# A change to a kernel

A Trainium2 kernel in raw Bass. Each change is traced through the code before it is run; then its result is given, and at the end why.

## The inputs

From the reference program:

~~~python
kernel_name = 'mk_gnn_resnorm_d4_gnn_r8_03eb74'
~~~

The reference program's inputs, by name, type and shape:

~~~text
x: float32 [1250, 1024]
src: int32 [21250]
dst: int32 [21250]
edge_type_8: int32 [21250]
L0_gnn_W: float32 [1024, 1024]
L0_gnn_b: float32 [1024]
L1_gnn_W_self0: float32 [1024, 1024]
L1_gnn_W_neigh0: float32 [1024, 1024]
L1_gnn_b0: float32 [1024]
L1_gnn_W_self1: float32 [1024, 1024]
L1_gnn_W_neigh1: float32 [1024, 1024]
L1_gnn_b1: float32 [1024]
L2_gnn_rms_w: float32 [1024]
L2_gnn_W_down: float32 [1024, 256]
L2_gnn_Wl: float32 [256, 256]
L2_gnn_Wr: float32 [256, 256]
L2_gnn_att: float32 [4, 64]
L2_gnn_W_up: float32 [256, 1024]
L3_gnn_weight: float32 [8, 1024, 1024]
L3_gnn_root: float32 [1024, 1024]
L3_gnn_bias: float32 [1024]
L3_gnn_w_gate: float32 [2048, 1024]
L3_gnn_b_gate: float32 [1024]
~~~

## The kernel

This version passes the check below. Parts that the changes do not touch are left out, as marked.

~~~python
from contextlib import ExitStack
import concourse.bass as bass
from concourse import mybir
F32 = mybir.dt.float32
F32R = mybir.dt.float32r
F16 = mybir.dt.float16
I32 = mybir.dt.int32
U16 = mybir.dt.uint16
ALU = mybir.AluOpType
ACT = mybir.ActivationFunctionType
AX = mybir.AxisListType
N = 1250
D = 1024
NT = 10
EP = 128
ET = 167
E_LAST = 41
NREL = 8
ROWS = [128] * 9 + [98]
CH = [(0, 418), (418, 416), (834, 416)]
TPAD = 1280
LN_EPS = 1e-5
RMS_EPS = 1e-6
NEG = -3.0e38
XS = 1024.0
WHOLE = 1.5 * 2.0 ** 23
KB = 1024
# ... lines 28 to 34 stand in the diff
YS = 56.0
BH = 2 * NBR
NS, NU = 16, 4
NSLAB = 12
X_LOADS = [("x", 7), *(("w", k) for k in range(8)), *(("x", p) for p in range(6, -1, -1))]
HS = 1024 * YS
NMX = 48
FOLD = [range(4 * n - 4, 4 * n) if 0 < n < 3 else range(8 + 104 * (n - 3) // 14, 8 + 104 * (n - 2) // 14) if 2 < n < 17 else range(0)
        for n in range(20)]
ONE_HOT = [range(0, E_LAST), range(E_LAST, 85), range(85, 129), range(129, ET)]
TALL = [NT] * BH
def behind(t):
    return min(max(int((t - 6) / (4.3 * NB)), 0), LAST_B)
SPLIT_SLAB = [behind(0 if q < NS else 31 + 52 * ((q - NS) // 8) + 3.25 * ((q - NS) % 8 + 1)) for q in range(16 * NBR)]
COUNTED = [range(t, min(t + 14, ET)) for t in range(0, ET, 14)]
GROUPS, GT = 51, 4
TILES = GROUPS * GT
NPAD = TILES * 128
FAR = 1 << 20
SOON = 112
NGB, NUB, NYB, NOH, NZX, NLW = 6, 5, 3, 4, 3, 4
LATE_SET = (0, 0, 0, 0, 1, 0)
BESIDE_BUILD = {3: 0, 4: 1, 5: 2, 6: 3}
AHEAD = 3
BESIDE = [[] for _ in range(GROUPS)]
for n in range(AHEAD, 30):
    BESIDE[44 * (n - AHEAD) // 27].append((3 + n // NT, n % NT))
BEFORE = [(3 + n // NT, n % NT) for n in range(AHEAD)]
# ... lines 63 to 66 left out
class Signal:
    counted = False
    def __init__(self, h, step=1):
        self.h, self.step, self.n, self.at, self.total = h, step, 0, {}, 0
    def tick(self, *key):
        self.n += self.step
        self.at[key] = self.n
        return self.h, self.step
    def __call__(self, *key):
        return self.h, self.at[key] if Signal.counted else self.at.get(key, 0)
    def now(self):
        return self.h, self.n
class Banks:
# ... lines 80 to 84 left out
    def take(self, *key, n=8, b=None):
# ... lines 86 to 88 left out
        self.of[key], self.former[key], self.holds[b] = b, self.holds[b], key
        return self.tiles[b]
    def empty(self, *key):
        return self.out[self.former[key]] if Signal.counted else self.out[None]
    def at(self, *key):
        return self.tiles[self.of.get(key, 0)]
    def taken_out(self, signal, *key):
        h, step = signal.tick("bank", *key)
        self.out[key] = signal.now()
# ... lines 98 to 101 left out
    def wait_ge(self, h, v):
        if v > self.seen.get(h, 0):
            self.seen[h] = v
            self.e.wait_ge(h, v)
class Rehearsal:
# ... lines 107 to 109 left out
    affine_select = iota = tensor_copy = tensor_tensor = tensor_scalar = scalar_tensor_tensor = tensor_reduce = op
# ... lines 111 to 113 left out
def dedupe_groups(t0, n):
    return [list(range(g, min(g + 4, t0 + n))) for g in range(t0, t0 + n, 4)]
SPANS = [(0, 6), (6, 17), *((t0, min(t0 + 17, ET)) for t0 in range(17, ET, 17))]
SPAN_OF = [span for span in SPANS for t in range(*span)]
DUP0 = [[(ts, slice(t0, t1) if ts[-1] == t1 - 1 else None) for ts in dedupe_groups(t0, t1 - t0)] for t0, t1 in SPANS]
SPANS_FIRST = len(SPANS) - 3
def program(nc, x, xt, src, dst, ety, w0, b0, ws0, wn0, bb0, ws1, wn1, bb1, rmsw, wdown, wl, wr, att, wup, wupt,
            wslab, wroot, bias, wgx, wgu, bgate, out):
    ctx = ExitStack()
    with ctx:
        def at(name, shape, dt, kb):
            return nc.alloc_sbuf_tensor_at(name, shape, dt, offset=BASE + int(kb * KB))
        def dram(name, shape, dt=F32):
            return nc.dram_tensor(name, shape, dt, kind="Internal").ap()
        T0 = [dram(f"T0_{i}", (TPAD, N), U16) for i in range(3)]
        CT = dram("CT", (128, 80))
        PT = dram("PT", (NPAD, 4), I32)
        GI = dram("GI", (1, GROUPS), I32)
        OH = dram("OH", (GROUPS, 128, GT, 128), F16)
        YD = dram("YD", (NREL * N, D))
        X3 = dram("X3", (N, D))
        ZX = dram("ZX", (N, D))
        EM = dram("EM", (TPAD, N * 4))
        X1 = dram("X1", (N, D))
        X2 = dram("X2", (N, D))
        HD = dram("HD", (N, D))
        ZD = dram("ZD", (N, D))
        BD = dram("BD", (N + 1, N))
        XL = dram("XL", (N, 256))
        XR = dram("XR", (N, 256))
        UD = dram("UD", (NBR, N, D))
        VD = dram("VD", (NBR, 2, 128, D))
        signals = []
        def steps(name):
            s = Signal(ctx.enter_context(nc.semaphore(name)))
            signals.append(s)
            return s
        def landed(name):
            s = Signal(ctx.enter_context(nc.semaphore(name)), 16)
# ... lines 153 to 159 stand in the diff
        ct_in, pt_put, cg_in = ([landed(f"{n}{i}") for i in range(2)] for n in ("ct_in", "pt_put", "cg_in"))
        recs_in, oh_out = landed("recs_in"), [landed(f"oh_out{i}") for i in range(2)]
        oh_in, rows_y = [landed(f"oh_in{i}") for i in range(NOH)], [landed(f"rows_y{i}") for i in range(NGB)]
        slab_in, bd_out = [landed(f"slab_in{i}") for i in range(NSLAB // 3)], landed("bd_out")
        x_in, x1_out = [landed(f"x_in{i}") for i in range(NX)], [landed(f"x1_out{i}") for i in range(NX)]
        w_in, t_out = [landed(f"w_in{i}") for i in range(2)], [landed(f"t_out{i}") for i in range(5)]
        t_in, h_in = [landed(f"t_in{i}") for i in range(5)], [landed(f"h_in{i}") for i in range(NL)]
        z_in, x2_out = [landed(f"z_in{i}") for i in range(NZ)], [landed(f"x2_out{i}") for i in range(NZ)]
        rf_in, vf_out = [landed(f"rf_in{i}") for i in range(6)], [landed(f"vf_out{i}") for i in range(3)]
        up_in = landed("up_in")
        ww_in = [[landed(f"ww_in{layer}{i}") for i in range(2)] for layer in range(2)]
        wd_in, wlr_in, xl_out, ed_out = landed("wd_in"), landed("wlr_in"), landed("xl_out"), landed("ed_out")
        slab_w, u_out = [landed(f"slab_w{i}") for i in range(6)], [landed(f"u_out{i}") for i in range(NU)]
        u_in, v_in = [landed(f"u_in{i}") for i in range(NUB)], [landed(f"v_in{i}") for i in range(2)]
        y_out, x3_out = [landed(f"y_out{i}") for i in range(NYB)], [landed(f"x3_out{i}") for i in range(2)]
        rows_in, em_put = [landed(f"rows_in{i}") for i in range(NG)], landed("em_put")
        dg_in = landed("dg_in")
        em_in = [landed(f"em_in{i}") for i in range(3)]
        wu_in, x2_in, bg_in = landed("wu_in"), landed("x2_in"), landed("bg_in")
        sx_in = landed("sx_in")
        late_in, zx_out = [landed(f"late_in{i}") for i in range(NLW)], [landed(f"zx_out{i}") for i in range(NZX)]
        xr_in = [landed(f"xr_in{i}") for i in range(3)]
        zx_in, out_put = [landed(f"zx_in{i}") for i in range(3)], [landed(f"out_put{i}") for i in range(3)]
        psum = Banks([ctx.enter_context(nc.psum_tensor(f"ps{i}", [128, 512], F32)) for i in range(8)], P.h)
        ident = at("ident", [128, 128], F32, 0)
        lmask = at("lmask", [128, 128], F32, 0.5)
        zero_w = at("zero_w", [128, N], F32, 200.46875)
        zero_c = zero_w[:, 0:N // 2].bitcast(U16)
        bc = at("bc", [128, D], F32, 3)
        ei = at("ei", [EP, 3, ET], I32, 7)
# ... lines 190 to 194 left out
        ef = at("ef", [EP, 3, ET], F32, 11.75)
        key = at("key", [EP, 2, ET], F32, 13.75)
# ... lines 197 to 262 left out
        zt = [at(f"zt{i}", [128, D], F32, kb) for i, kb in enumerate((3, 11.75, O + 128, O + 132))]
# ... lines 264 to 269 left out
        wm = [at(f"wm{layer}", [128, 16], F32, kb) for layer, kb in enumerate((19.4375, 17.0625))]
# ... lines 271 to 275 left out
        lt = [at(f"lt{i}", [128, D], F32, O + kb) for i, kb in enumerate((103.5, 107.5, 163.5, 167.5))]
        zl = [at(f"zl{i}", [128, D], F32, kb) for i, kb in enumerate(
# ... lines 278 to 292 left out
        ue = [at(f"ue{i}", [128, 512], F32, kb) for i, kb in enumerate((1, 3, 5, O + 168.25))]
# ... lines 294 to 300 left out
        smx = at("smx", [128, NREL + 1], F32, 16.9375)
# ... lines 302 to 332 left out
        total = at("total", [128, NT * D], F32, O)
        sums = [total[:, 512 * j:NT * D] for j in range(2)]
        which = [at(f"which{i}", [128, GT, 128], F16, 1 + i) for i in range(2)]
# ... lines 336 to 343 left out
        on = [at(f"on{i}", [128, D], F32, O + 136 + 4 * i) for i in range(3)]
# ... lines 345 to 355 left out
        def tensor(pe):
            w = Waits(pe)
            psum.start()
            def sum_of(ap, pairs):
                for q, (l, r) in enumerate(pairs):
# ... lines 361 to 366 left out
            def equal_keys(n, ts, room=5):
                ps = psum.take("eq", n, ts[0], n=room)
                w.wait_ge(*V("key"))
                w.wait_ge(*G("const"))
                w.wait_ge(*psum.empty("eq", n, ts[0]))
                for m, t in enumerate(ts):
# ... lines 373 to 376 left out
            def degrees(c):
# ... lines 378 to 381 left out
                for m, t in enumerate(ONE_HOT[c]):
# ... lines 383 to 386 left out
            def counts(c):
# ... lines 388 to 391 left out
                for m, t in enumerate(COUNTED[c]):
                    i = pe.matmul(psum.at("ct")[:, 0:80], cell_a[:, m, :], cell_b[:, m, :], start=(t == 0), stop=(t == ET - 1))
                i.then_inc(*P.tick("ct", c))
            def project(n):
# ... lines 396 to 400 left out
                w.wait_ge(*paced[m % 2]("load", m))
                w.wait_ge(*paced[(m - 1) % 2]("load", m - 1))
# ... lines 403 to 422 left out
            for groups in DUP0[:SPANS_FIRST]:
                for ts, _ in groups:
# ... lines 425 to 429 left out
            for n in range(20):
                project(n)
                if n < 3:
                    for ts, _ in DUP0[SPANS_FIRST + n]:
# ... lines 434 to 452 left out
            def first_layer(i, j, k):
                r = ROWS[i]
                ps = psum.at("z", i, j)
                for q, y in enumerate((yhi, ylo)):
# ... lines 457 to 498 left out
            for d in TURN_D:
# ... lines 500 to 503 left out
                for g in range(3):
                    ps = psum.take("am", d, g)
                    w.wait_ge(*psum.empty("am", d, g))
                    turn(ps, [(ps[0:ROWS[k], 128 * m:128 * m + r], bp[0:r, d, 128 * k:128 * k + ROWS[k]].bitcast(F32),
                               ident[0:r, 0:r]) for m, k in enumerate(groups_of(g))]).then_inc(*P.tick("am", d, g))
# ... lines 509 to 518 left out
            for layer in range(2):
                for q in range(4):
# ... lines 521 to 539 left out
                    if layer == 0 and q == 1:
# ... lines 541 to 543 left out
                        pe.matmul(ps[:, 0:NBR], smx[0:NBR, NREL:].broadcast_to([NBR, 128]), ident[0:NBR, 0:NBR], start=True,
# ... lines 545 to 624 left out
            for g, (i, h) in enumerate(heads):
                r, s = ROWS[i], (4 * i + h) % 6
                w.wait_ge(*A("exp", i, h))
                for k0 in range(3):
                    ps = psum.take("pt", i, h, k0, n=6)
                    w.wait_ge(*psum.empty("pt", i, h, k0))
                    turn(ps, [(ps[0:ROWS[k], 128 * m:128 * m + r], pb[s][0:r, 128 * k:128 * k + ROWS[k]], ident[0:r, 0:r])
                              for m, k in enumerate(groups_of(k0))]).then_inc(*P.tick("pt", i, h, k0))
# ... lines 633 to 703 left out
            pe.matmul(ps[:, 0:3], smx[0:3, NREL:].broadcast_to([3, 128]), ident[0:3, 0:3], start=True,
# ... lines 705 to 758 left out
                if i + 1 < NT:
                    turn_u(i + 1)
                gate(i)
        def rsqrt(dve, w, y, v, t, *key):
            w.wait_ge(*A("sqrt", *key))
            dve.reciprocal(y, y).then_inc(*V.tick())
            w.wait_ge(*V.now())
            dve.tensor_tensor(t, v, y, ALU.mult).then_inc(*V.tick())
            w.wait_ge(*V.now())
            dve.tensor_tensor(t, t, y, ALU.mult).then_inc(*V.tick())
            w.wait_ge(*V.now())
            dve.tensor_scalar(out=t, in0=t, scalar1=-0.5, scalar2=1.5, op0=ALU.mult, op1=ALU.add).then_inc(*V.tick())
            w.wait_ge(*V.now())
            dve.tensor_tensor(y, y, t, ALU.mult).then_inc(*V.tick("rsqrt", *key))
        def rstd(dve, w, stage, i0, i1):
            w.wait_ge(*V.now())
            dve.tensor_scalar(out=vpe[:, i0:i1], in0=mvb[:, i0:i1, 1], scalar1=LN_EPS, scalar2=None,
                              op0=ALU.add).then_inc(*V.tick("vpe", stage, i0))
            rsqrt(dve, w, rsd[:, i0:i1], vpe[:, i0:i1], nmr[:, i0:i1], stage, i0)
            w.wait_ge(*V.now())
            s = V.tick(stage, i0)
            for i in range(i0, i1):
                V.at[stage, i] = V.n
            dve.scalar_tensor_tensor(out=nmr[:, i0:i1], in0=mvb[:, i0:i1, 0], scalar=-1.0, in1=rsd[:, i0:i1],
                                     op0=ALU.mult, op1=ALU.mult).then_inc(*s)
        def vector(dve):
            w = Waits(dve)
            def aggregate(i, n):
# ... lines 787 to 795 stand in the diff
            dve.tensor_copy(step[:, :], step_i[:, :]).then_inc(*V.tick())
            dve.tensor_scalar(out=nodes16[:, :], in0=ident[:, :], scalar1=float(N), scalar2=None, op0=ALU.mult).then_inc(*V.tick())
            dve.tensor_scalar(out=wmask[:, :], in0=lmask[:, :], scalar1=256.0, scalar2=1.0, op0=ALU.mult, op1=ALU.add).then_inc(
                *V.tick())
            w.wait_ge(*G("ef"))
            dve.tensor_copy(ends16[:, :, :], ef[:, 0:2, :]).then_inc(*V.tick())
            dve.scalar_tensor_tensor(out=key[:, 0, :], in0=ef[:, 1, :], scalar=float(N), in1=ef[:, 0, :],
                                     op0=ALU.mult, op1=ALU.add).then_inc(*V.tick("key"))
            eq_turn = [0]
            def equal_keys(n, ts, s):
                w.wait_ge(*P("eq", n, ts[0]))
                w.wait_ge(*V("key"))
                ps = psum.at("eq", n, ts[0])
                for m, t in enumerate(ts):
                    pv, j = ps[0:EP, EP * m:EP * m + EP], eq_turn[0] % 4
                    eq_turn[0] += 1
                    w.wait_ge(V.h, max(V.n - 3, 0))
                    done = psum.taken_out(V, "eq", n, ts[0]) if t == ts[-1] else V.tick()
                    dve.scalar_tensor_tensor(out=eqj[:, j, :], in0=pv, scalar=key[:, n, t:t + 1], in1=wmask[0:EP, 0:EP],
                                             op0=ALU.is_equal, op1=ALU.mult, accum_out=cnt[:, n, t:t + 1]).then_inc(*done)
                if s is None:
                    return
                w.wait_ge(*V.now())
                dve.tensor_scalar(out=dup[:, n, s], in0=cnt[:, n, s], scalar1=255.5, scalar2=None, op0=ALU.is_ge).then_inc(*V.tick())
                dve.tensor_scalar(out=ef[:, n, s], in0=key[:, n, s], scalar1=trash[0:EP, n:n + 1], scalar2=-1.0,
                                  op0=ALU.subtract, op1=ALU.mult).then_inc(*V.tick())
                w.wait_ge(*V.now())
                dve.tensor_tensor(ef[:, n, s], ef[:, n, s], dup[:, n, s], ALU.mult).then_inc(*V.tick())
                w.wait_ge(*V.now())
                dve.tensor_copy(times[:, s], cnt[:, n, s]).then_inc(*V.tick())
                dve.tensor_tensor(adr[:, n, s], ef[:, n, s], key[:, n, s], ALU.add).then_inc(*V.tick("adr", n, ts[-1]))
            def project(n):
                i, j = n // 2, n % 2
                r, c = ROWS[i], slice(512 * j, 512 * j + 512)
                w.wait_ge(*P("y", n))
                w.wait_ge(*b_in("b0"))
                dve.tensor_tensor(yraw[0:r, i, c], psum.at("y", n)[0:r, :], bc[0:r, c], ALU.add).then_inc(
                    *psum.taken_out(V, "y", n))
            def low_fold(q):
                w.wait_ge(*A("rf", q))
                dve.tensor_tensor(sf[q % 6][:, 1, :], rf[q % 6][:, :], sf[q % 6][:, 0, :].bitcast(F32), ALU.subtract).then_inc(
                    *V.tick())
                dve.tensor_reduce(out=wmx[:, q:q + 1], in_=rf[q % 6][:, :], axis=AX.X, op=ALU.max,
                                  apply_absolute_value=True).then_inc(*V.tick("sf", q))
            def whole(to, by):
                w.wait_ge(*V.now())
                dve.tensor_scalar(out=to, in0=to, scalar1=1.0 / by, scalar2=None, op0=ALU.mult).then_inc(*V.tick())
                w.wait_ge(*V.now())
                dve.tensor_scalar(out=to, in0=to, scalar1=WHOLE, scalar2=None, op0=ALU.add).then_inc(*V.tick())
                w.wait_ge(*V.now())
                dve.tensor_scalar(out=to, in0=to, scalar1=WHOLE, scalar2=None, op0=ALU.subtract).then_inc(*V.tick())
# ... lines 847 to 852 stand in the diff
                dve.tensor_scalar(out=at_, in0=at_, scalar1=10239.0, scalar2=None, op0=ALU.min).then_inc(*V.tick())
                dve.tensor_copy(wide[:, :], wide_i[:, :]).then_inc(*V.tick())
                w.wait_ge(*V.now())
                dve.tensor_copy(adr[:, 1, :], at_).then_inc(*V.tick("cells"))
                dve.tensor_scalar(out=key[:, 1, :], in0=at_, scalar1=-39.5, scalar2=None, op0=ALU.add).then_inc(*V.tick())
                whole(key[:, 1, :], 80.0)
                dve.scalar_tensor_tensor(out=cnt[:, 1, :], in0=key[:, 1, :], scalar=-80.0, in1=at_, op0=ALU.mult,
                                         op1=ALU.add).then_inc(*V.tick())
            def cell_hot(c):
                t0, n = COUNTED[c][0], len(COUNTED[c])
                if c == 0:
                    w.wait_ge(*t0_fill0("t0"))
                    w.wait_ge(*paced[0]("t0", 1))
                    w.wait_ge(*paced[1]("t0", 2))
                    w.wait_ge(*bd_out())
                else:
                    w.wait_ge(*P("ct", c - 1))
                w.wait_ge(*V.now())
                for to, v, width in ((cell_a, key, 128), (cell_b, cnt, 80)):
                    dve.tensor_tensor(to[:, 0:n, :], v[:, 1, t0:t0 + n, None].broadcast_to([EP, n, width]),
                                      wide[:, None, 0:width].broadcast_to([EP, n, width]), ALU.is_equal).then_inc(
                        *V.tick("cells", c))
            def one_over_counts():
                w.wait_ge(*P("ct", len(COUNTED) - 1))
                dve.tensor_scalar(out=shares[:, :], in0=psum.at("ct")[:, 0:80], scalar1=1.0, scalar2=None, op0=ALU.max).then_inc(
                    *psum.taken_out(V, "ct"))
                w.wait_ge(*V.now())
                dve.reciprocal(shares[:, :], shares[:, :]).then_inc(*V.tick("shares"))
            def sources():
# ... lines 882 to 885 left out
                dve.tensor_copy(sab[:, 0, :], ei[:, 0, :]).then_inc(*V.tick())
                w.wait_ge(*V.now())
                dve.tensor_scalar(out=sab[:, 1, :], in0=sab[:, 0, :], scalar1=-15.5, scalar2=1.0 / 32.0, op0=ALU.add,
                                  op1=ALU.mult).then_inc(*V.tick())
                w.wait_ge(*V.now())
                dve.tensor_scalar(out=sab[:, 1, :], in0=sab[:, 1, :], scalar1=WHOLE, scalar2=None, op0=ALU.add).then_inc(
                    *V.tick())
                w.wait_ge(*V.now())
                dve.tensor_scalar(out=sab[:, 1, :], in0=sab[:, 1, :], scalar1=WHOLE, scalar2=None, op0=ALU.subtract).then_inc(
                    *V.tick())
                w.wait_ge(*V.now())
                dve.scalar_tensor_tensor(out=sab[:, 0, :], in0=sab[:, 1, :], scalar=-32.0, in1=sab[:, 0, :], op0=ALU.mult,
                                         op1=ALU.add).then_inc(*V.tick())
            def one_hot(c):
                t0, n = ONE_HOT[c][0], len(ONE_HOT[c])
                if c > 0:
                    w.wait_ge(*P("degs", c - 1))
                w.wait_ge(*V.now())
                for to, m, width in ((oha, 1, 40), (ohb, 0, 32)):
                    dve.tensor_tensor(to[:, 0:n, :], sab[:, m, t0:t0 + n, None].broadcast_to([EP, n, width]),
                                      step[:, None, 0:width].broadcast_to([EP, n, width]), ALU.is_equal).then_inc(
                        *V.tick("oh", c))
            def largest_piece(layer, j):
                w.wait_ge(*ww_in[layer][j % 2](j))
                dve.tensor_reduce(out=wm[layer][:, j:j + 1], in_=ww_[layer][j % 2][:, :, :], axis=AX.XY, op=ALU.max,
                                  apply_absolute_value=True).then_inc(*V.tick("wm", layer, j))
            def largest_of(layer):
# ... lines 913 to 921 stand in the diff
                              op0=ALU.mult).then_inc(*psum.taken_out(V, "wmean"))
            w.wait_ge(*V.now())
            dve.tensor_tensor(upt[:, :, :], upt[:, :, :], wmean[:, None, :].broadcast_to([128, 8, 256]),
                              ALU.subtract).then_inc(*V.tick("upt"))
            cells()
            def low_y(i):
                r = ROWS[i]
                for j in range(2):
                    c = slice(512 * j, 512 * j + 512)
                    w.wait_ge(*A("yhi", i, j))
                    dve.scalar_tensor_tensor(out=ylo[0:r, i, c], in0=yraw[0:r, i, c], scalar=dis[0:r, i:i + 1],
                                             in1=yhi[0:r, i, c].bitcast(F32), op0=ALU.mult,
                                             op1=ALU.subtract).then_inc(*V.tick("y", i, j))
            def add_slabs(k):
                r, s0, s1 = ROWS[k], slab[3 * k % NSLAB], slab[(3 * k + 1) % NSLAB]
                w.wait_ge(*slab_in[k % (NSLAB // 3)](k))
                dve.tensor_tensor(s0[0:r, :], s0[0:r, :], s1[0:r, :], ALU.add).then_inc(*V.tick("slab1", k))
            def whole_slab(k):
                r, s0, s2 = ROWS[k], slab[3 * k % NSLAB], slab[(3 * k + 2) % NSLAB]
                w.wait_ge(*V("slab1", k))
                if k == 1:
                    w.wait_ge(*P("fold", 2 * NFR - 1, 1))
                if k == 4:
                    for f in vf_out:
                        w.wait_ge(*f("last"))
                if k == 8:
                    w.wait_ge(*ct_out("ct"))
                dve.scalar_tensor_tensor(out=bp[0:r, k, :], in0=s0[0:r, :], scalar=1.0, in1=s2[0:r, :], op0=ALU.mult,
# ... lines 950 to 953 left out
            for n in range(20):
# ... lines 955 to 971 left out
                if n < 3:
                    for ts, columns in DUP0[SPANS_FIRST + n]:
# ... lines 974 to 1118 left out
            def finish_inner(q, i):
# ... lines 1120 to 1122 left out
                w.wait_ge(*b_in("bb0"))
# ... lines 1124 to 1130 left out
            def edge_places(q, i):
                if (q, i) == (0, 0):
# ... lines 1133 to 1135 left out
                    whole(e_rel[:, :], 1280.0)
                elif (q, i) == (0, 1):
# ... lines 1138 to 1141 left out
                    whole(e_bkt[:, :], 128.0)
                elif (q, i) == (0, 2):
                    dve.scalar_tensor_tensor(out=rec[:, :, 1], in0=e_bkt[:, :], scalar=-128.0, in1=e_dst[:, :], op0=ALU.mult,
                                             op1=ALU.add).then_inc(*V.tick())
                    dve.tensor_copy(e_tmp[:, :], ei[:, 0, :]).then_inc(*V.tick())
                    dve.memset(rec[:, :, 3:4], 0.0).then_inc(*V.tick())
                    w.wait_ge(*V.now())
                    dve.scalar_tensor_tensor(out=rec_i[:, :, 0], in0=e_rel[:, :], scalar=float(N), in1=e_tmp[:, :], op0=ALU.mult,
# ... lines 1150 to 1170 left out
                elif (q, i) == (1, 0):
# ... lines 1172 to 1176 left out
                    whole(grp[:, :], 512.0)
# ... lines 1178 to 1198 left out
                elif (q, i) == (1, 4):
                    w.wait_ge(*V.now())
                    dve.tensor_scalar(out=e_tmp[:, :], in0=e_pos[:, :], scalar1=-63.5, scalar2=None, op0=ALU.add).then_inc(*V.tick())
                    whole(e_tmp[:, :], 128.0)
                    dve.tensor_scalar(out=e_tmp[:, :], in0=e_tmp[:, :], scalar1=float(1 - 128 * TILES), scalar2=None,
                                      op0=ALU.mult).then_inc(*V.tick())
                    w.wait_ge(*V.now())
                    dve.scalar_tensor_tensor(out=place[:, :], in0=e_pos[:, :], scalar=float(TILES), in1=e_tmp[:, :], op0=ALU.mult,
                                             op1=ALU.add).then_inc(*V.tick())
                elif (q, i) == (1, 5):
# ... lines 1209 to 1213 left out
                    dve.tensor_scalar(out=tile_i[:, :], in0=tile_f[:, :], scalar1=float(NT - 1), scalar2=float(D), op0=ALU.min,
# ... lines 1215 to 1225 left out
            def finish_outer(q, i):
# ... lines 1227 to 1230 left out
                w.wait_ge(*b_in("bb1"))
# ... lines 1232 to 1250 left out
            for layer in range(2):
# ... lines 1252 to 1256 left out
                for q in range(4):
# ... lines 1258 to 1274 left out
                    if layer == 0 and q == 0:
                        w.wait_ge(*P("bmx"))
                        dve.tensor_reduce(out=smx[0:NBR, NREL:], in_=psum.at("bmx")[0:NBR, 0:128], axis=AX.X, op=ALU.max).then_inc(
                            *psum.taken_out(V, "bmx"))
                        w.wait_ge(*V.now())
                        dve.tensor_scalar(out=smx[0:NBR, NREL:], in0=smx[0:NBR, NREL:], scalar1=1e-30, scalar2=1.0 / YS,
# ... lines 1281 to 1292 left out
                    for i in range(NT):
                        if layer == 0:
# ... lines 1295 to 1300 left out
                            if (q, i) == (1, 9):
                                w.wait_ge(*b_in("bb0"))
# ... lines 1303 to 1412 left out
            for b, t0 in enumerate(range(0, ET, NB)):
                a, m = b % NG, min(NB, ET - t0)
                zl_, zr_, to = gl[a][:, 0:m, :], gr[a][:, 0:m, :], ee[:, t0:t0 + m, :].rearrange("p m h -> p (m h)")
# ... lines 1416 to 1428 left out
                dve.tensor_tensor(ee[:, t0:t0 + m, :], ee[:, t0:t0 + m, :], cg[:, t0:t0 + m, None].broadcast_to([EP, m, 4]),
# ... lines 1430 to 1480 left out
            for g, (i, h) in enumerate(heads):
# ... lines 1482 to 1535 left out
            dve.tensor_reduce(out=smx[0:3, NREL:], in_=psum.at("smx")[0:3, 0:128], axis=AX.X, op=ALU.max).then_inc(
                *psum.taken_out(V, "smx"))
            w.wait_ge(*V.now())
            dve.tensor_scalar(out=smx[0:3, NREL:], in0=smx[0:3, NREL:], scalar1=1e-30, scalar2=1.0 / YS,
# ... lines 1540 to 1639 left out
            def mix(i):
                r, z = ROWS[i], zz[i % 2]
                w.wait_ge(*G("zx", i))
                w.wait_ge(*G("th", i))
# ... lines 1644 to 1657 left out
                aggregate(i, 2)
                rstd(dve, w, "rs4", i, i + 1)
            low_u(0)
            for i in range(NT):
                if i + 1 < NT:
                    low_u(i + 1)
                mix(i)
        def scalar(act):
            w = Waits(act)
            def root_of(y, v, vector_step, *key):
                w.wait_ge(*vector_step)
                act.activation(y, v, ACT.Sqrt).then_inc(*A.tick("sqrt", *key))
            def copy(o, i, *key):
                return act.activation(o, i, ACT.Copy).then_inc(*A.tick(*key))
            def load_fold(q):
                if q >= 6:
                    w.wait_ge(*V("sf", q - 6))
                act.dma_start(rf[q % 6][:, :], wslab[q // 8, q % 8]).then_inc(*rf_in[q % 6].tick(q))
            def put_fold(g):
                for m in range(2):
                    n = 2 * g + m
                    w.wait_ge(*P("fold", g, m))
                    if n >= 3:
                        w.wait_ge(*vf_out[n % 3](n - 3))
                    t = psum.taken_out(A, "fold", g, m)
                    act.activation(vf[n % 3][:, :], psum.at("fold", g, m)[:, :], ACT.Copy).then_inc(*t)
                    w.wait_ge(*A.now())
# ... lines 1685 to 1696 stand in the diff
                load_fold(q)
            w.wait_ge(*V("upt"))
            copy(ups[:, 0, :, :], upt[:, :, :], "ups")
            for q in range(16 * NFR):
                if q >= 6:
                    w.wait_ge(*P("sf", q - 6))
                w.wait_ge(*rf_in[q % 6](q))
                copy(sf[q % 6][:, 0, :], rf[q % 6][:, :], "rf", q)
                if q + 5 < 16 * NFR:
                    load_fold(q + 5)
                if q % 8 == 3 and q > 8:
                    put_fold(q // 8 - 1)
            put_fold(2 * NFR - 1)
            for f in vf_out:
                f.at["last",] = f.n
            root_of(dis[:, :], deg[:, :], V("deg"), "dis")
            w.wait_ge(*V("rsqrt", "dis"))
            for i in range(NT):
                r = ROWS[i]
                for j in range(2):
                    c = slice(512 * j, 512 * j + 512)
                    act.mul(yhi[0:r, i, c], yraw[0:r, i, c], dis[0:r, i:i + 1]).then_inc(*A.tick("yhi", i, j))
            def turned_rows(stage, i, split):
                r = ROWS[i]
                for h in range(2):
                    pv = four(psum.at(stage, i, h), r)
                    s = (slice(None), slice(4 * h, 4 * h + 4), slice(128 * i, 128 * i + r))
# ... lines 1724 to 1928 left out
            def exponentials(i, h):
# ... lines 1930 to 1934 left out
                if h == 3:
                    w.wait_ge(*G("apart", i, h))
# ... lines 1937 to 1952 left out
            for g, (i, h) in enumerate(heads):
# ... lines 1954 to 1991 left out
            def bias_in_sums(i):
                w.wait_ge(*P("x3T", i, 1))
                w.wait_ge(*x3_out[i // 5]("x3"))
                w.wait_ge(*b_in("bias"))
# ... lines 1996 to 2096 left out
                act.activation(th[i % 2][0:r, :], sums[0][0:r, D * i:D * i + D], ACT.Tanh).then_inc(*A.tick("tanh", i))
            def put_out(i):
                r = ROWS[i]
                root_of(rsd[:, i:i + 1], vpe[:, i:i + 1], V("vpe", "rs4", i), "rs4", i)
                w.wait_ge(*V("rs4", i))
                act.activation(on[i % 3][0:r, :], on[i % 3][0:r, :], ACT.Identity, scale=rsd[0:r, i:i + 1],
                               bias=nmr[0:r, i:i + 1]).then_inc(*A.tick("outn", i))
            high_u(0)
            tanh_u(0)
            for i in range(NT):
                if i + 1 < NT:
                    high_u(i + 1)
                    tanh_u(i + 1)
                put_out(i)
        def gpsimd(pool):
            w = Waits(pool)
            pool.memset(ei[:, :, :], 0).then_inc(*G.tick("ei"))
            pool.memset(zero_w[:, :], 0.0).then_inc(*G.tick("zero_w"))
            pool.memset(ident[:, :], 0.0).then_inc(*G.tick("ident"))
            pool.memset(lmask[:, :], 1.0).then_inc(*G.tick("lmask"))
            w.wait_ge(*G("ident"))
            pool.affine_select(out=ident[:, :], in_=ident[:, :], compare_op=ALU.not_equal, fill=1.0, base=0,
                               pattern=[[-1, 128]], channel_multiplier=1).then_inc(*G.tick())
            w.wait_ge(*G("lmask"))
            pool.affine_select(out=lmask[:, :], in_=lmask[:, :], compare_op=ALU.is_gt, fill=0.0, base=0,
                               pattern=[[-1, 128]], channel_multiplier=1).then_inc(*G.tick())
            pool.iota(step_i[:, :], pattern=[[1, 64]], base=0, channel_multiplier=0).then_inc(*G.tick())
            pool.iota(wide_i[:, :], pattern=[[1, 128]], base=0, channel_multiplier=0).then_inc(*G.tick())
# ... lines 2125 to 2135 stand in the diff
                    out=flat, out_offset=bass.IndirectOffsetOnAxis(ap=adr[:, n, t:t + 1], axis=0),
                    in_=times[:, t:t + 1], in_offset=None, bounds_check=bound, oob_is_err=True, compute_op=ALU.add)
            for t, n in enumerate(ORDER):
                if n == 0:
                    w.wait_ge(*t0_fill0("t0"))
                else:
                    w.wait_ge(*paced[n - 1]("t0", n))
# ... lines 2143 to 2148 stand in the diff
                if t >= 2:
                    w.wait_ge(*ct_in[t % 2](t - 2))
                pool.indirect_dma_start(
                    out=cnt[:, 1, t:t + 1], out_offset=None, in_=CT.rearrange("a b -> (a b)").rearrange("(c d) -> c d", d=1),
                    in_offset=bass.IndirectOffsetOnAxis(ap=adr[:, 1, t:t + 1], axis=0)).then_inc(*ct_in[t % 2].tick(t))
            def put_record(t):
                if t >= 2:
                    w.wait_ge(*pt_put[t % 2](t - 2))
                to, of = (place[:, t:t + 1], rec_i[:, t, :]) if t < SOON else (rest_i[:, t - SOON, 4:5], rest_i[:, t - SOON, 0:4])
                pool.indirect_dma_start(
                    out=PT, out_offset=bass.IndirectOffsetOnAxis(ap=to, axis=0), in_=of,
                    in_offset=None, bounds_check=NPAD - 1, oob_is_err=True).then_inc(*pt_put[t % 2].tick(t))
            def multiplicity(t):
                w.wait_ge(*bd_out("bd"))
                if t >= 2:
                    w.wait_ge(*cg_in[t % 2](t - 2))
                pool.indirect_dma_start(
                    out=cg[:, t:t + 1], out_offset=None, in_=BD.rearrange("a b -> (a b)").rearrange("(c d) -> c d", d=1),
                    in_offset=bass.IndirectOffsetOnAxis(ap=adr[:, 0, t:t + 1], axis=0)).then_inc(*cg_in[t % 2].tick(t))
            w.wait_ge(*ct_out("ct"))
            w.wait_ge(*V("cells"))
            for t in range(ET):
                share(t)
            for t in range(ET):
                multiplicity(t)
            w.wait_ge(*V("rec"))
            w.wait_ge(*pt_fill("pt"))
            for t in range(SOON):
# ... lines 2177 to 2181 left out
            def put_logits(t):
# ... lines 2183 to 2185 left out
                pool.indirect_dma_start(
                    out=diag, out_offset=bass.IndirectOffsetOnAxis(ap=adr[:, 0, t:t + 1], axis=0),
                    in_=ee[:, t, :], in_offset=None, bounds_check=TPAD * N - 1, oob_is_err=True).then_inc(*em_put.tick("last"))
            w.wait_ge(*xl_out("last"))
            for t in range(ET):
# ... lines 2191 to 2193 left out
                for to, table, row in ((gl, XL, 0), (gr, XR, 1)):
                    pool.indirect_dma_start(
                        out=to[a][:, m, :], out_offset=None, in_=table,
                        in_offset=bass.IndirectOffsetOnAxis(ap=ei[:, row, t:t + 1], axis=0)).then_inc(
# ... lines 2198 to 2204 left out
            for g, (i, h) in enumerate(heads):
                if h == 3:
# ... lines 2207 to 2210 left out
                    pool.tensor_copy(pb[g % 6][0:r, :], eb[i % 3][0:r, :, h]).then_inc(*G.tick("apart", i, h))
# ... lines 2212 to 2224 left out
            pool.iota(col_i[:, :], pattern=[[1, 128]], base=0, channel_multiplier=0).then_inc(*G.tick())
            w.wait_ge(*G.now())
            pool.tensor_copy(col[:, :], col_i[:, :]).then_inc(*G.tick())
            w.wait_ge(*G.now())
            w.wait_ge(*recs_in("recs"))
            for g in range(GROUPS):
# ... lines 2231 to 2233 left out
                for m in range(GT):
                    t = GT * g + m
                    pool.tensor_scalar(out=which[a][:, m, :], in0=col[:, :], scalar1=recs[:, t, 1:2], scalar2=None,
                                       op0=ALU.is_equal).then_inc(*G.tick("which", g))
                w.wait_ge(*G("which", g))
                pool.dma_start(OH[g], which[a][:, :, :]).then_inc(*oh_out[a].tick(g))
            for s in y_out:
                w.wait_ge(*s("last"))
            w.wait_ge(*P("y3", NBR - 1, 9, 1))
            for t in range(TILES):
                a = t % NGB
                if t >= NGB:
                    w.wait_ge(*V("yl", t - NGB))
                pool.indirect_dma_start(
                    out=yg[a][:, :], out_offset=None, in_=YD, in_offset=bass.IndirectOffsetOnAxis(ap=recs_i[:, t, 0:1], axis=0),
                    bounds_check=NREL * N - 1, oob_is_err=False).then_inc(*rows_y[a].tick(t))
            for i in range(NT):
                r = ROWS[i]
                w.wait_ge(*zx_in[i % 3](i))
                w.wait_ge(*bg_in("bgate"))
                pool.tensor_tensor(zr[i % 3][0:r, :], zr[i % 3][0:r, :], bgr[0:r, :], ALU.add).then_inc(*G.tick("zx", i))
                w.wait_ge(*A("tanh", i))
                w.wait_ge(*xr_in[i % 3](i))
                pool.tensor_tensor(th[i % 2][0:r, :], th[i % 2][0:r, :], xr[i % 3][0:r, :], ALU.subtract).then_inc(*G.tick("th", i))
        def sync(sp):
            w = Waits(sp)
            def fill(table, value, r0, r1):
                u = value.shape[1]
                n = (r1 - r0) // 128 * (table.shape[1] // u)
                return sp.dma_start(table[r0:r1, :].rearrange("(p a) (b f) -> p (a b) f", p=128, f=u),
                                    value[:, None, :].broadcast_to([128, n, u]), allow_slow_non_contiguous=False)
            def bias_rows(v):
                return sp.dma_start(bc[:, :], v.rearrange("(a n) -> a n", a=1).broadcast_to([128, D]))
            w.wait_ge(*G("ei"))
# ... lines 2268 to 2287 stand in the diff
                        w.wait_ge(*V("ups"))
                    elif j < 2:
                        w.wait_ge(*P("am", 9, 2))
                    else:
                        w.wait_ge(*V("wm", layer, j - 2))
                    sp.dma_start(ww_[layer][j % 2][:, :, :], sage_weights[layer][j // 8][j % 8]).then_inc(
                        *ww_in[layer][j % 2].tick(j))
            for j in range(16):
                load_piece_of(0, j)
            w.wait_ge(*V("shares"))
            sp.dma_start(CT, shares[:, :]).then_inc(*ct_out.tick("ct"))
            def load_x(i):
                sp.dma_start(zt[i % NX][0:ROWS[i], :], x[128 * i:128 * i + ROWS[i], :]).then_inc(*x_in[i % NX].tick(i))
            def load_next_x(i):
                w.wait_ge(*P("xT", i - NX, 1))
                w.wait_ge(*x1_out[i % NX](i - NX))
                load_x(i)
            for u in range(30):
                k, n = u // 3, u % 3
                w.wait_ge(*t0_add[n]("last"))
                if u >= NSLAB:
                    w.wait_ge(*V("slab1" if (u - NSLAB) % 3 == 1 else "slab02", (u - NSLAB) // 3))
                elif u == 0:
                    w.wait_ge(*P("y", 15))
                sp.dma_start(slab[u % NSLAB][0:ROWS[k], :], T0[n][128 * k:128 * k + ROWS[k], :]).then_inc(*slab_in[k % (NSLAB // 3)].tick(k))
            w.wait_ge(*P("fold", 2 * NFR - 1, 1))
            w.wait_ge(*V("y", 0, 0))
# ... lines 2315 to 2386 left out
            bias_rows(bb0).then_inc(*b_in.tick("bb0"))
# ... lines 2388 to 2407 left out
            bias_rows(bb1).then_inc(*b_in.tick("bb1"))
# ... lines 2409 to 2488 left out
            bias_rows(bias).then_inc(*b_in.tick("bias"))
# ... lines 2490 to 2569 left out
            for s in signals:
                if s.step == 16:
                    w.wait_ge(s.h, s.total)
        def count_steps():
# ... lines 2574 to 2576 left out
            for s in signals:
                s.total, s.n = s.n, 0
# ... lines 2579 to 2596 left out
_INS = ["x", "x_t", "src", "dst", "edge_type_8", "L0_gnn_W", "L0_gnn_b", "L1_gnn_W_self0", "L1_gnn_W_neigh0", "L1_gnn_b0",
# ... lines 2598 to 2629 left out
~~~

## The check

Each version is built for the chip and then run in the instruction-level simulator with its race detector on. The run must end, and the outputs must be finite and agree with the reference within bounds. A version can fail by a data race, a semaphore race, a deadlock, NaN or inf, wrong values, a read of memory that it has not written, or a refusal by the build. The simulator fills memory that was never written with NaN and refuses most reads of bytes that still belong to an earlier tile.

## Change 1, to the kernel above

~~~diff
--- before.py
+++ after.py
@@ -28,7 +28,7 @@
 BASE = 16512
 NX, NL, NZ, NB, NPT, LAG = 4, 4, 10, 3, 11, 5
 NG, LAST_B = 3, (ET - 1) // NB
-ORDER = ([0, 1, 0, 1] + [2, 1, 0] * ET)[:ET]
+ORDER = ([0, 1] * 7 + [2, 1, 0] * ET)[:ET]
 TURN_D = (8, 9, 2, 3, 4, 5, 6, 7, 0, 1)
 NBR = 7
 NFR = NBR
@@ -153,7 +153,7 @@
             signals.append(s)
             return s
         P, V, A, G = steps("tensor_done"), steps("vector_done"), steps("scalar_done"), steps("gpsimd_done")
-        edges, edges_to, t0_fill0, b_in = landed("edges"), landed("edges_to"), landed("t0_fill0"), landed("b_in")
+        edges, types, t0_fill0, b_in = landed("edges"), landed("types"), landed("t0_fill0"), landed("b_in")
         paced = [landed(f"paced{i}") for i in range(2)]
         em_fill, t0_add = landed("em_fill"), [landed(f"t0_add{i}") for i in range(3)]
         ct_out, pt_fill, gi_out = landed("ct_out"), landed("pt_fill"), landed("gi_out")
@@ -787,9 +787,8 @@
                 r = ROWS[i]
                 w.wait_ge(*V.now())
                 dve.bn_aggr(mvb[0:r, i, :], stb[0:r, i, 0:n, :].rearrange("p a b -> p (a b)")).then_inc(*V.tick())
-            w.wait_ge(*edges("edges"))
-            w.wait_ge(*edges_to("edges"))
-            dve.tensor_copy(ef[:, :, :], ei[:, :, :]).then_inc(*V.tick("ef"))
+            w.wait_ge(edges.h, edges.total)
+            dve.tensor_copy(ef[:, 0:2, :], ei[:, 0:2, :]).then_inc(*V.tick("ef"))
             w.wait_ge(*G("const"))
             dve.tensor_copy(trash[:, :], trash_i[:, :]).then_inc(*V.tick())
             dve.tensor_copy(ident16[:, :], ident[:, :]).then_inc(*V.tick())
@@ -847,6 +846,7 @@
                 w.wait_ge(*V.now())
             def cells():
                 at_ = dup[:, 1, :]
+                w.wait_ge(*G("types"))
                 dve.scalar_tensor_tensor(out=at_, in0=ef[:, 2, :], scalar=1280.0, in1=ef[:, 1, :], op0=ALU.mult,
                                          op1=ALU.add).then_inc(*V.tick())
                 w.wait_ge(*V.now())
@@ -913,9 +913,12 @@
                 w.wait_ge(*V.now())
                 dve.tensor_reduce(out=wl_[:, layer, 0:2], in_=wm[layer][:, :].rearrange("p (n j) -> p n j", n=2), axis=AX.X,
                                   op=ALU.max).then_inc(*V.tick("wl", layer))
-            for groups in DUP0[:SPANS_FIRST]:
+            for n, groups in enumerate(DUP0[:SPANS_FIRST]):
                 for ts, columns in groups:
                     equal_keys(0, ts, columns)
+                if n == 2:
+                    w.wait_ge(*types("types"))
+                    dve.tensor_copy(ef[:, 2, :], ei[:, 2, :]).then_inc(*V.tick("types"))
             dve.memset(mvb[:, :, :], 1.0).then_inc(*V.tick())
             w.wait_ge(*P("wmean"))
             dve.tensor_scalar(out=wmean[:, :], in0=psum.at("wmean")[:, 0:256], scalar1=1.0 / D, scalar2=None,
@@ -1685,12 +1688,12 @@
                     act.dma_start(VD[g // 2, m, :, 512 * (g % 2):512 * (g % 2) + 512], vf[n % 3][:, :]).then_inc(*vf_out[n % 3].tick(n))
             w.wait_ge(*G("ei"))
             whole = ET * (EP - 1)
-            act.dma_start(ei[0:EP - 1, 1, :], dst[0:whole].rearrange("(p t) -> p t", t=ET)).then_inc(*edges_to.tick())
+            act.dma_start(ei[0:EP - 1, 1, :], dst[0:whole].rearrange("(p t) -> p t", t=ET)).then_inc(*edges.tick())
             act.dma_start(ei[EP - 1:EP, 1, 0:E_LAST], dst[whole:whole + E_LAST].rearrange("(p t) -> p t", p=1)).then_inc(
-                *edges_to.tick())
-            act.dma_start(ei[0:EP - 1, 2, :], ety[0:whole].rearrange("(p t) -> p t", t=ET)).then_inc(*edges_to.tick())
+                *edges.tick())
+            act.dma_start(ei[0:EP - 1, 2, :], ety[0:whole].rearrange("(p t) -> p t", t=ET)).then_inc(*types.tick())
             act.dma_start(ei[EP - 1:EP, 2, 0:E_LAST], ety[whole:whole + E_LAST].rearrange("(p t) -> p t", p=1)).then_inc(
-                *edges_to.tick("edges"))
+                *types.tick("types"))
             w.wait_ge(*paced[0]("t0", 1))
             act.dma_start(upt[:, :, :], wupt).then_inc(*up_in.tick("up"))
             for q in range(5):
@@ -2125,11 +2128,12 @@
             pool.iota(trash_i[:, 0:1], pattern=[[0, 1]], base=N * N, channel_multiplier=1).then_inc(*G.tick())
             pool.iota(trash_i[:, 1:2], pattern=[[0, 1]], base=NREL * N * N, channel_multiplier=1).then_inc(*G.tick())
             pool.memset(onesf[:, :], 1.0).then_inc(*G.tick("const"))
-            w.wait_ge(*V("ef"))
-            for n, v in ((1, N), (2, NREL)):
-                pool.affine_select(out=ef[:, n, :], in_=ef[:, n, :], compare_op=ALU.is_gt, fill=float(v),
+            def past_the_last(n, fill, key):
+                w.wait_ge(*V(key))
+                pool.affine_select(out=ef[:, n, :], in_=ef[:, n, :], compare_op=ALU.is_gt, fill=float(fill),
                                    base=ET * (EP - 1) + E_LAST, pattern=[[-1, ET]], channel_multiplier=-ET).then_inc(
-                    *G.tick("ef"))
+                    *G.tick(key))
+            past_the_last(1, N, "ef")
             def add_counts(table, n, t, bound):
                 flat = table.rearrange("a b -> (a b)").rearrange("(c d) -> c d", d=1)
                 return pool.indirect_dma_start(
@@ -2143,6 +2147,8 @@
                 w.wait_ge(*t0_add[n].now())
                 w.wait_ge(*V("adr", 0, SPAN_OF[t][1] - 1))
                 add_counts(T0[n], 0, t, TPAD * N - 1).then_inc(*t0_add[n].tick(t))
+                if t == 16:
+                    past_the_last(2, NREL, "types")
             for s in t0_add:
                 s.at["last",] = s.n
             def share(t):
@@ -2268,20 +2274,21 @@
             whole = ET * (EP - 1)
             sp.dma_start(ei[0:EP - 1, 0, :], src[0:whole].rearrange("(p t) -> p t", t=ET)).then_inc(*edges.tick())
             sp.dma_start(ei[EP - 1:EP, 0, 0:E_LAST], src[whole:whole + E_LAST].rearrange("(p t) -> p t", p=1)).then_inc(
-                *edges.tick("edges"))
+                *edges.tick())
             w.wait_ge(*G("zero_w"))
-            w.wait_ge(*edges("edges"))
-            w.wait_ge(*edges_to("edges"))
+            w.wait_ge(edges.h, edges.total)
             fill(T0[0], zero_c, 0, TPAD).then_inc(*t0_fill0.tick("t0"))
             fill(T0[1], zero_c, 0, TPAD).then_inc(*paced[0].tick("t0", 1))
-            fill(T0[2], zero_c, 0, TPAD).then_inc(*paced[1].tick("t0", 2))
             sp.dma_start(BD[N:N + 1, :], zero_w[0:1, :]).then_inc(*bd_out.tick())
             for m, (a, k) in enumerate(X_LOADS):
                 s = paced[m % 2]
                 w.wait_ge(*s.now())
                 to, of = (wt[:, k, :], w0[:, k, :]) if a == "w" else (xin[:, N * k:N * k + N], xt[:, N * k:N * k + N])
                 sp.dma_start(to, of).then_inc(*s.tick("load", m))
-            bias_rows(b0).then_inc(*b_in.tick("b0"))
+                if (a, k) == ("w", 7):
+                    bias_rows(b0).then_inc(*b_in.tick("b0"))
+                    w.wait_ge(*paced[1].now())
+                    fill(T0[2], zero_c, 0, TPAD).then_inc(*paced[1].tick("t0", 2))
             def load_piece_of(layer, j):
                 if j < 16:
                     if j < 2 and layer == 0:
~~~

### Trace

1. The hunks, in order.
 - `ORDER` now starts with seven `[0, 1]` pairs (14 entries), then `[2, 1, 0]`.
 - Semaphore `edges_to` goes and `types` appears.
 - Vector start: one wait for `edges.total`, and only `ef[:, 0:2]` is copied.
 - `cells` gains a wait `G("types")`.
 - Vector: after span index 2, a wait for `types` and a copy of `ef[:, 2, :]`.
 - Scalar: the dst loads tick `edges`, the type loads tick `types`.
 - Gpsimd: the mask becomes `past_the_last`, run for row 1 early and for row 2 after t = 16.
 - Sync: both src loads tick `edges` without a key; the wait is on the total. The `T0[2]` fill and the `b0` load move inside the `X_LOADS` loop, after `("w", 7)`.

2. `ORDER` by hand: t = 0..13 give 0,1,...,0,1; t = 14 is 2, t = 15 is 1, t = 16 is 0, t = 17 is 2, and so on up to t = 166. All three tables are used, so `s.at["last",] = s.n` is non-zero for each. Before every add the Pool waits `t0_add[n].now()`, so no two accumulates into one table are in flight. The DMA page of the Trainium skill says that an accumulate must wait for the earlier DMA's semaphore. That holds here for adjacent adds such as t = 14 and 17. The slabs add all three tables, so moving a column from one table to another keeps the sum.

3. `edges`: can 64 be met too early? The increments are sync 2 x 16 and scalar 2 x 16, four DMAs on two queues. `s.total, s.n = s.n, 0` stores 64 after the rehearsal, and both waits ask for 64. Only the full increment of all four reaches that, whatever their order. An intermediate wait on this semaphore would be unsafe, but none is printed. In the rehearsal `total` is 0, and `if v > self.seen.get(h, 0)` emits nothing. Any unseen `edges("edges")` would have lost its key; none shows in the printed lines. The shared use by two issuing queues is a small doubt: the Trainium skill advises one dedicated semaphore for DMA and does not say that two queues may not feed one.

4. `types`: the scalar queue issues two loads, ticks 16 and 32, and the second carries the key. Vector waits `types("types")` = 32, the whole total. The rows `ei[:, 2, :]` were zeroed by the Pool memset and scalar waits `G("ei")` first, so the unused columns of partition 127 hold 0 and not NaN.

5. Who reads `ef[:, 2, :]`, and when? Vector writes it at key "types"; the Pool's `w.wait_ge(*V(key))` precedes its `affine_select`; `cells` waits `G("types")` and then reads it. `ef[:, 1, :]` is masked by `past_the_last(1, N, "ef")`, and vector still waits `G("ef")` before making `key` from it. The fills N and NREL match the old pairs. Between the copy and the mask, vector works on `ef[:, 0, s]`, `key[:, 0]`, `cnt[:, 0]` and `dup[:, 0]`, which are other bytes. The later places (`edge_places`) follow `cells` on vector. No race remains here.

6. Does the extra V tick disturb `w.wait_ge(V.h, max(V.n - 3, 0))`? The slot `eqj[:, j]` was last written four comparisons back. With only comparisons between, that is tick V.n - 3; any other tick between puts it further back. The wait covers it in both cases.

7. Can the new waits form a cycle? Pool at t = 16 has done `add_counts`, then waits V("types"). Vector reaches that after spans (0,6), (6,17), (17,34), each needing `P("eq", ...)`. PE `equal_keys` needs V("key"), G("const") and banks emptied by vector, all before any Pool add. Pool at t = 0 needs `V("adr", 0, 5)`, at t = 6..16 `V("adr", 0, 16)`. Vector produces both without the Pool's adds. Then `cells` waits `G("types")`, which needs Pool t = 14, hence the `T0[2]` fill.

8. Sync up to that fill waits for `G("ei")`, `G("zero_w")`, `edges` = 64 and `paced` values, never for vector or PE. So the fill is issued while vector sits in `cells`. The chain is sync, Pool, vector, with no edge back.

9. `paced` by hand. `paced[0]`: the T0[1] fill gives 16, then m = 0,2,4,6,8 give 32,48,64,80,96. `paced[1]`: m = 1 waits for 0 and gives 16; m = 3,5,7 give 32,48,64. `("w", 7)` is m = 8. After it, `w.wait_ge(*paced[1].now())` waits for 64, and the fill gives 80 as `("t0", 2)`. m = 9 waits for 80 and gives 96; m = 15, the last, gives 144. One DMA at a time is in flight on each semaphore, so the PE's wait for load 7 (64) cannot be filled by pieces of the fill. Pool and `cell_hot` look up 80 by key. Values agree.

10. Does the later fill read `zero_c` after someone overwrote it? It is bytes of `zero_w`. `cell_hot(0)` waits for `t0_fill0`, `paced[0]("t0", 1)`, `paced[1]("t0", 2)` and `bd_out()`, so the moved fill is still covered. Could the loads of m = 1..8 have relied on the old early fill, since old m = 1 waited for it? The `T0[0]` fill and the `BD` write read the same bytes with no wait on their own semaphores before those loads. The addresses of `wt` and `xin` are left out. The last project results need x piece 0, m = 15, which is after the fill.

11. `T0[2]` in DRAM: the first accumulate, t = 14, waits for 80, so the zeros are there. The slab load u = 2 waits `t0_add[2]("last")`.

12. `b0` is issued after m = 8 instead of m = 15. It writes `bc` at 3..7 KiB. `ei` starts at 7 KiB, so the two do not touch. The old place waited only on more of sync's own `paced` loads, which order nothing on the compute engines. So the move loses no ordering against a user of those bytes. `b_in("b0")` is still the first tick, 16; the next one, `bb0`, stays far later on sync.

13. Names: `for n, groups in enumerate(...)` binds a loop variable in `vector`, and the helpers take `n` as a parameter. `past_the_last(n, fill, key)` takes its three names as parameters. `V("types")` and `G("types")` are each ticked exactly once. The operands are F32/I32 SBUF copies on vector and an SBUF select on the Pool, legal as before.

14. Weighing: nothing certain was found. The riskiest new access is the late `T0[2]` fill, which reads `zero_c` and zeroes the table before t = 14; it is closed by `w.wait_ge(*paced[n - 1]("t0", n))` and by the same key in `cell_hot`. The remaining doubts are `edges` being fed from two queues, closed by waiting for the whole total, and readers in omitted lines. The forecast is a pass.

Verdict before the run: it passes the check (chance of passing: 87 in 100).

### Result

The version passed the check. It also gave the right result on a Trainium2 chip.

## Why change 1 passed

A near version failed with a semaphore race:

~~~text
SemaphoreRace: SP (I-373) waits for semaphore $104 edges >= 32, which can be met by SP (I-369) (incremented it to 16), Activation (I-25469) (incremented it to 32) and also by SP (I-370) (incremented it to 48), Activation (I-25470) (incremented it to 64): on hardware the wait may pass after either.
~~~

From that version to this one:

~~~diff
--- before.py
+++ after.py
@@ -788,5 +788,5 @@
                 w.wait_ge(*V.now())
                 dve.bn_aggr(mvb[0:r, i, :], stb[0:r, i, 0:n, :].rearrange("p a b -> p (a b)")).then_inc(*V.tick())
-            w.wait_ge(*edges("ends"))
+            w.wait_ge(edges.h, edges.total)
             dve.tensor_copy(ef[:, 0:2, :], ei[:, 0:2, :]).then_inc(*V.tick("ef"))
             w.wait_ge(*G("const"))
@@ -1692,5 +1692,4 @@
             act.dma_start(ei[EP - 1:EP, 1, 0:E_LAST], dst[whole:whole + E_LAST].rearrange("(p t) -> p t", p=1)).then_inc(
                 *edges.tick())
-            edges.at["ends",] = edges.n
             act.dma_start(ei[0:EP - 1, 2, :], ety[0:whole].rearrange("(p t) -> p t", t=ET)).then_inc(*types.tick())
             act.dma_start(ei[EP - 1:EP, 2, 0:E_LAST], ety[whole:whole + E_LAST].rearrange("(p t) -> p t", p=1)).then_inc(
@@ -2277,7 +2276,6 @@
             sp.dma_start(ei[EP - 1:EP, 0, 0:E_LAST], src[whole:whole + E_LAST].rearrange("(p t) -> p t", p=1)).then_inc(
                 *edges.tick())
-            edges.at["ends",] = edges.n
             w.wait_ge(*G("zero_w"))
-            w.wait_ge(*edges("ends"))
+            w.wait_ge(edges.h, edges.total)
             fill(T0[0], zero_c, 0, TPAD).then_inc(*t0_fill0.tick("t0"))
             fill(T0[1], zero_c, 0, TPAD).then_inc(*paced[0].tick("t0", 1))
~~~

The weakest spot is `edges`, now fed by four DMAs issued by two engines: two src loads from SP and two dst loads from Activation, 16 each, 64 in all. The line that keeps it right is `w.wait_ge(edges.h, edges.total)`, used on both vector and sync. `total` is taken from the counting pass by `s.total, s.n = s.n, 0`, so it includes both queues' increments, and 64 cannot be reached with any of the four missing.

The near version waited `edges("ends")`, a key set by `edges.at["ends",] = edges.n` on both issuing engines. The message shows SP I-373 asking for only 32, which I-369 with Activation I-25469 can meet, and also I-370 with I-25470. The likely source is the assignment on sync, which records only the increments traced by then. A wait of 32 therefore does not say which loads have landed.

The rule comes from the message (a wait that can also be met by increments it did not count, ordered neither after it nor after those it counted); the DMA page agrees for DMAs in flight on one semaphore. The kernel before this change was protected by separate semaphores, `edges` and `edges_to`, each fed by one engine and waited at its final key. `types` keeps that form: two loads from one queue, waited at 32, its whole total.

The trace in hindsight. The forecast was right. Step 3 decided it: four increments of 16, a wait for 64, and the remark that an intermediate wait on this semaphore would be unsafe, which is what the near version met. The pass settles, in the simulator, the two-queue doubt of step 3 and the left-out `wt` and `xin` addresses of step 10; the chip run gave the right result. Step 10's claim that the last project results need m = 15 rested on left-out lines, and step 8's claim that the fill is issued while vector sits in `cells` was a guess at timing.

To carry over. When DMAs from two issuing engines are moved onto one semaphore, check that each wait asks for the sum of all their increments, except those ordered after the wait or after the increments it counts, and that a value recorded while one engine is traced is not taken for that sum.
